# A change to a kernel

A Trainium2 kernel in raw Bass. Each change is traced through the code before it is run; then its result is given, and at the end why.

## The inputs

From the reference program:

~~~python
kernel_name = 'mk_sandwich_d1_jaxref_r4_d31c33'
~~~

The reference program's inputs, by name, type and shape:

~~~text
L0_attn_x: float32 [1, 2048, 1024]
L0_attn_Wq: float32 [1024, 1024]
L0_attn_Wkv: float32 [1024, 512]
L0_attn_Wo: float32 [1024, 1024]
L0_attn_bo: float32 [1024]
L0_ffn_gate_Wq: int32 [2752, 512]
L0_ffn_up_Wq: int32 [2752, 512]
L0_ffn_down_Wq: int32 [1024, 1376]
L0_ffn_gate_scale: float32 [2752, 16]
L0_ffn_gate_zero: float32 [2752, 16]
L0_ffn_up_scale: float32 [2752, 16]
L0_ffn_up_zero: float32 [2752, 16]
L0_ffn_down_scale: float32 [1024, 43]
L0_ffn_down_zero: float32 [1024, 43]
~~~

## The kernel

This version passes the check below. Parts that the changes do not touch are left out, as marked.

~~~python
from contextlib import ExitStack
import concourse.bass as bass
from concourse import mybir
P = 128
BANK = 512
F32, F16, BF16, I32 = mybir.dt.float32, mybir.dt.float16, mybir.dt.bfloat16, mybir.dt.int32
ALU = mybir.AluOpType
ACT = mybir.ActivationFunctionType
AX = mybir.AxisListType
EPS = 1e-5
HEADS, GROUPS = 32, 8
QGROUP = 64
XS = 16.0
WS = 1024.0
QS = 16.0
CS = 64.0
HS = 16.0
MS = QS * QS
MASKED = -1.0e30
LEAST = -3.0e38
def build_constants(nc, ident, identb, causal, ones, sem):
    zeroed, made = sem("consts_zeroed"), sem("consts_made")
    with nc.Block() as block:
        @block.gpsimd
        def _(pool):
            nc.gpsimd.memset(ident[:], 0.0)
            nc.gpsimd.memset(identb[:], 0.0)
            nc.gpsimd.memset(ones[:], 1.0)
            nc.gpsimd.memset(causal[:], 0.0).then_inc(zeroed, 1)
            pool.wait_ge(zeroed, 1)
            for m in (ident, identb):
                nc.gpsimd.affine_select(out=m[:], in_=m[:], compare_op=ALU.not_equal, fill=1.0, base=0,
                                        pattern=[[-1, P]], channel_multiplier=1)
            nc.gpsimd.affine_select(out=causal[:], in_=causal[:], compare_op=ALU.is_ge, fill=MASKED, base=0,
                                    pattern=[[-1, P]], channel_multiplier=1).then_inc(made, 1)
class RowNorm:
    def __init__(self, nc, ctx, sem, name, in_scale, out_scale):
        self.nc = nc
        self.keep, self.root_scale = in_scale ** -2, (in_scale / out_scale) ** 2
        sb = lambda n, s: ctx.enter_context(nc.sbuf_tensor(f"{name}_{n}", s, F32))
        self.stats, self.mv = sb("stats", [P, 2, 2, 6]), sb("mv", [P, 2, 2])
        self.var, self.root, self.rstd = sb("var", [P, 2]), sb("root", [P, 2]), sb("rstd", [P, 2])
        self.stats_done, self.stats_seen, self.aggr_done, self.var_done, self.root_done, self.rstd_done = (
            sem(f"{name}_{n}") for n in
            ("stats_done", "stats_seen", "aggr_done", "var_done", "root_done", "rstd_done"))
    def on_vector(self, dve, r, wait_source, source, target, done):
        nc = self.nc
        for s in range(2):
            wait_source(s)
            rows = source(s)
            half = rows.shape[-1] // 2
            nc.vector.bn_stats(self.stats[:, s, 0, :], rows[:, 0:half])
            nc.vector.bn_stats(self.stats[:, s, 1, :], rows[:, half:]).then_inc(self.stats_done, 1)
# ... lines 54 to 58 left out
        nc.vector.tensor_scalar(self.var[:], self.mv[:, :, 1], self.keep, EPS, ALU.mult, ALU.add
# ... lines 60 to 63 left out
        for s in range(2):
            nc.vector.tensor_scalar(target(s), source(s), self.mv[:, s, 0:1], self.rstd[:, s:s + 1],
                                    ALU.subtract, ALU.mult).then_inc(done, 1)
# ... lines 67 to 70 left out
def project_qk(nc, x, wq, wkv, ident, x_hi, x_lo, w_hi, w_lo, wv_hi, wv_lo, qk_hi, qk_lo, sem):
    T, D = x.shape
    KC = D // P
    QK = qk_hi.shape[0]
    NB, TILES, COLS = T // BANK, BANK // P, QK // P
# ... lines 76 to 78 left out
    assert COLS == 2 * RING
# ... lines 80 to 84 left out
    norm_done, turned, x_cut_hi, x_cut_lo = (sem("b_" + n) for n in ("norm_done", "turned", "x_cut_hi", "x_cut_lo"))
# ... lines 86 to 89 left out
    with ExitStack() as ctx:
        sb = lambda n, s, d=F32: ctx.enter_context(nc.sbuf_tensor("b_" + n, s, d))
        X, XN = sb("x", [P, TILES, D]), sb("xn", [P, TILES, D])
        W = sb("w", [P, WBUF, D + 2 * VC])
        HI, LO = sb("hi", [P, RING, BANK], F16), sb("lo", [P, RING, BANK], F16)
        norm = RowNorm(nc, ctx, sem, "b_norm", 1.0, XS)
        XT = ctx.enter_context(nc.psum_tensor("b_xt", [P, KC * P], F32))
        PS = ctx.enter_context(nc.psum_tensor("b_ps", [P, RING, BANK], F32))
# ... lines 98 to 102 left out
        def of_kind(ap, kind):
            return ap.rearrange("p (g two d) -> p two g d", two=2, g=GROUPS)[:, kind]
        def columns(w, wv, i, kind):
            return (wv[:, i, :] if kind else w[:, i, D:D + VC]).rearrange("p (g d) -> p g d", g=GROUPS)
# ... lines 107 to 114 left out
        def _(sp):
            def load_tile(b, s):
                sp.dma_start(X[:, s, :], x[bass.ds((TILES * b + s) * P, P), :]).then_inc(x_loaded[s], 16)
            def body(b, first, last):
# ... lines 119 to 122 left out
                for c in range(COLS):
                    r = c % RING
                    sp.wait_ge(hi_done, COLS * b + c + 1)
                    sp.dma_start(qk_hi[c * P:(c + 1) * P, bass.ds(b * BANK, BANK)], HI[:, r, :]
                                 ).then_inc(hi_stored[r], 16)
                    sp.wait_ge(lo_done, COLS * b + c + 1)
                    sp.dma_start(qk_lo[c * P:(c + 1) * P, bass.ds(b * BANK, BANK)], LO[:, r, :]
# ... lines 130 to 132 left out
            for i in range(KC):
                if i >= WBUF:
                    sp.wait_ge(w_cut_lo, 3 * (i - WBUF) + 3)
                sp.dma_start(W[:, i % WBUF, 0:D], wq[i * P:(i + 1) * P, :]).then_inc(w_loaded[i % WBUF], 16)
                sp.dma_start(W[:, i % WBUF, D:], wkv[i * P:(i + 1) * P, :]).then_inc(w_loaded[i % WBUF], 16)
# ... lines 138 to 142 left out
        def _(pe):
            def turn(b, s):
# ... lines 145 to 150 left out
                for c in range(KC):
                    last = nc.tensor.transpose(turned_rows(b, s)[:, c * P:(c + 1) * P], XN[:, s, c * P:(c + 1) * P], ident[:])
                last.then_inc(turned, 1)
            def column_chunk(b, c, k):
                wh, wl = (w[:, k, c * P:(c + 1) * P] for w in (w_hi, w_lo))
                xh, xl = (x[:, k, bass.ds(b * BANK, BANK)] for x in (x_hi, x_lo))
# ... lines 157 to 181 left out
        def _(act):
            def cut_tile(b, s):
                act.wait_ge(turned, TILES * b + s + 1)
# ... lines 185 to 202 left out
            for i in range(KC):
                act.wait_ge(w_loaded[i % WBUF], 32 * (i // WBUF) + 32)
                nc.scalar.activation(w_hi[:, i, 0:D], W[:, i % WBUF, 0:D], ACT.Copy, scale=WS).then_inc(w_cut_hi, 1)
                for kind in range(2):
                    nc.scalar.activation(columns(w_hi, wv_hi, i, kind), of_kind(W[:, i % WBUF, D:], kind),
# ... lines 208 to 210 left out
        def _(dve):
            def normalise_pair(b, pair):
                at = 2 * pair
                norm.on_vector(dve, 2 * b + pair, lambda s: dve.wait_ge(x_loaded[at + s], 16 * b + 16),
                               lambda s: X[:, at + s, :], lambda s: XN[:, at + s, :], norm_done)
# ... lines 216 to 219 left out
            def body(b, first, last):
                for c in range(COLS):
# ... lines 222 to 224 left out
                    nc.vector.scalar_tensor_tensor(LO[:, c % RING, :], PS[:, c % RING, :], out_scale,
                                                   HI[:, c % RING, :], ALU.mult, ALU.subtract).then_inc(lo_done, 1)
# ... lines 227 to 235 left out
            for i in range(KC):
                dve.wait_ge(w_cut_hi, 3 * i + 3)
                nc.vector.scalar_tensor_tensor(w_lo[:, i, 0:D], W[:, i % WBUF, 0:D], WS, w_hi[:, i, 0:D],
                                               ALU.mult, ALU.subtract).then_inc(w_cut_lo, 1)
                for kind in range(2):
                    nc.vector.scalar_tensor_tensor(
                        columns(w_lo, wv_lo, i, kind), of_kind(W[:, i % WBUF, D:], kind), WS, columns(w_hi, wv_hi, i, kind),
                        ALU.mult, ALU.subtract).then_inc(w_cut_lo, 1)
            all_blocks(dve, body)
def attend(nc, x_hi, x_lo, wv_hi, wv_lo, qk_hi, qk_lo, v_sb, ident, identb, causal, ones, c_hi, c_lo, sem):
    T = qk_hi.shape[1]
    D = c_hi.shape[1] * P
    HD = D // HEADS
    NT, NB, REP = T // P, T // BANK, HEADS // GROUPS
    TPB = BANK // P
    STACK = 3 * HD
    RING = 5
    HALF = BANK // 2
    exp_scale = float(HD) ** -0.5 / MS
    VC = wv_hi.shape[2]
    assert REP * HD == P and GROUPS % 2 == 0 and TPB == 4
    steps, last_of, first_of = [], {}, {}
    for b in range(NB):
        first_of[b] = len(steps)
        d = TPB * b
        steps += [(b, [(k, 0, BANK, 0)]) for k in range(d + 1)]
        steps.append((b, [(d + 1, P, 3 * P, 0), (d + 3, 3 * P, P, 3 * P)]))
        steps.append((b, [(d + 2, 2 * P, 2 * P, 0)]))
# ... lines 264 to 295 stand in the diff
        for a in range(first, last - 2, 2):
            sums += [(b, a, a + 1, 0, a + 3), (b, a, a + 1, 1, a + 4)]
        sums.append((b, last, None, 1, last + 1))
        sums += [(b, last - 2, last - 1, 0, last + 2), (b, last - 2, last - 1, 1, last + 2)]
    sums.sort(key=lambda e: e[4])
    SUMS = len(sums)
    pairs = sorted({(a, c) for _, a, c, _, _ in sums if c is not None})
    first_sum = {b: min(n for n, e in enumerate(sums) if e[0] == b) for b in range(NB)}
    last_sum = {b: max(n for n, e in enumerate(sums) if e[0] == b) for b in range(NB)}
    freed_by = {}
    for n, (_, a, c, _, _) in enumerate(sums):
        freed_by[a] = n
        if c is not None:
            freed_by[c] = n
    added = sem("c_added")
    part_added = sem("c_part_added")
    sums_done = sem("c_sums_done")
    stack_loaded = [sem(f"c_stack_loaded{p}") for p in range(2)]
    heads_loaded = [sem(f"c_heads_loaded{p}") for p in range(2)]
    max_stored = sem("c_max_stored")
    unit_done, maxed, max_done = sem("c_unit_done"), sem("c_maxed"), sem("c_max_done")
    turn_done, row_written = sem("c_turn_done"), sem("c_row_written")
    scores_done, exp_done, pv_done = sem("c_scores_done"), sem("c_exp_done"), sem("c_pv_done")
    ctx_read, sum_read, normed = sem("c_ctx_read"), sem("c_sum_read"), sem("c_normed")
    inverted, spread = sem("c_inverted"), sem("c_spread")
    v_product, v_done = sem("c_v_product"), sem("c_v_done")
    ctx_hi_done, ctx_lo_done, filled = sem("c_ctx_hi_done"), sem("c_ctx_lo_done"), sem("c_filled")
    EARLY = NT // 4
# ... lines 324 to 334 stand in the diff
        S2 = ps("s2", [P, 2, BANK])
        CTX, SUM = ps("ctx", [P, BANK]), ps("sum", [P, BANK])
        block = ctx.enter_context(nc.Block())
        def prob(g, s, lo, hi):
            slot = REP * ((STEPS * g + s) % RING)
            return PROB[:, slot:slot + REP, lo:hi]
        @block.sync
# ... lines 342 to 352 stand in the diff
                sp.dma_start(QH[:, buf, :], qk_hi[g * P:(g + 1) * P, :]).then_inc(heads_loaded[buf], 16)
# ... lines 354 to 397 stand in the diff
                    n = REP * (STEPS * g + s) + h
                    if n >= 2:
                        pe.wait_ge(exp_done, n - 1)
# ... lines 401 to 407 stand in the diff
                                                    start=False, stop=True)
                    last.then_inc(scores_done, 1)
            def products(g, s):
                b, parts = steps[s]
                pe.wait_ge(exp_done, REP * (STEPS * g + s + 1))
                if s == first_of[b] and NB * g + b:
                    pe.wait_ge(ctx_read, NB * g + b)
                for k, q, w, at in parts:
                    for h in range(REP):
                        last = nc.tensor.matmul(CTX[h * HD:(h + 1) * HD, q:q + w], v_sb[:, k, g * HD:(g + 1) * HD],
                                                prob(g, s, at, at + w)[:, h, :],
                                                start=(s == first_of[b]), stop=(s == last_of[b]))
                last.then_inc(pv_done, 1)
            def sums_after(g, s):
                for n, (b, a, c, half, place) in enumerate(sums):
                    if place != s:
# ... lines 424 to 430 stand in the diff
                        last = nc.tensor.matmul(SUM[h * HD:(h + 1) * HD, half * HALF:(half + 1) * HALF], ones[:],
                                                prob(g, a, at, at + HALF)[:, h, :],
                                                start=(n == first_sum[b]), stop=(n == last_sum[b]))
                    last.then_inc(sums_done, 1)
            def half_value_tile(i, half):
                if half == 0 and i >= 2:
                    pe.wait_ge(v_done, i - 1)
                KC = x_hi.shape[1]
                for k in range(half * KC // 2, (half + 1) * KC // 2):
                    xh, xl = (x[:, k, i * P:(i + 1) * P] for x in (x_hi, x_lo))
                    o = S2[:, i % 2, 0:VC]
                    nc.tensor.matmul(o, xh, wv_hi[:, k, :], start=(k == 0), stop=False)
                    nc.tensor.matmul(o, xh, wv_lo[:, k, :], start=False, stop=False)
                    last = nc.tensor.matmul(o, xl, wv_hi[:, k, :], start=False, stop=(k == KC - 1))
                if half:
                    last.then_inc(v_product, 1)
            halves = [(i, half) for i in range(NT) for half in range(2)]
# ... lines 448 to 480 stand in the diff
            products(GROUPS - 1, STEPS - 1)
            for s in range(STEPS, STEPS + 3):
                sums_after(GROUPS - 1, s)
        @block.scalar
        def _(act):
            for i in range(NT):
                act.wait_ge(v_product, i + 1)
                nc.scalar.activation(v_sb[:, i, :], S2[:, i % 2, 0:VC], ACT.Copy, scale=1.0 / (XS * WS)
                                     ).then_inc(v_done, 1)
            def read_context(g, b):
                n = NB * g + b
                act.wait_ge(pv_done, STEPS * g + last_of[b] + 1)
                if n >= 2:
                    act.wait_ge(normed, n - 1)
                nc.scalar.activation(C[:, b % 2, :], CTX[:, :], ACT.Copy, scale=CS).then_inc(ctx_read, 1)
            for g in range(GROUPS):
                for s in range(STEPS):
                    w = step_width[s]
                    if s >= RING:
                        act.wait_ge(sums_done, SUMS * g + freed_by[s - RING] + 1)
                    elif g:
                        act.wait_ge(sums_done, SUMS * (g - 1) + freed_by[s - RING + STEPS] + 1)
                    for h in range(REP):
                        act.wait_ge(scores_done, REP * (STEPS * g + s) + h + 1)
                        nc.scalar.activation(prob(g, s, 0, w)[:, h, :], S2[:, h % 2, 0:w], ACT.Exp,
                                             scale=exp_scale).then_inc(exp_done, 1)
                    for b in range(NB - 1):
                        if s == last_of[b] + 1:
                            read_context(g, b)
                    if g and s == 0:
                        read_context(g - 1, NB - 1)
# ... lines 512 to 537 stand in the diff
                    dve.wait_ge(sums_done, SUMS * g + last_sum[b] + 1)
                    nc.vector.transpose(ST[:, :], SUM[:, :]).then_inc(sum_read, 1)
                elif i == 1:
                    dve.wait_ge(sum_read, n + 1)
                    nc.vector.reciprocal(RT[:, :], ST[:, 0:BANK:HD]).then_inc(inverted, 1)
                elif i == 2:
                    dve.wait_ge(inverted, n + 1)
                    if n:
                        dve.wait_ge(normed, n)
                    nc.vector.transpose(R[:, :], RT[:].rearrange("p (c o) -> p c o", o=1)
                                        .broadcast_to([P, BANK // HD, HD])).then_inc(spread, 1)
                else:
                    if n >= 2:
                        dve.wait_ge(ctx_lo_done, n - 1)
# ... lines 552 to 567 stand in the diff
                        if 0 <= i < 4:
# ... lines 569 to 580 stand in the diff
        def _(pool):
            def cut_context(g, b):
                n = NB * g + b
                at = slice(b * BANK, (b + 1) * BANK)
                pool.wait_ge(normed, n + 1)
                nc.gpsimd.tensor_copy(c_hi[:, g, at], CN[:, b % 2, :]).then_inc(ctx_hi_done, 1)
                pool.wait_ge(ctx_hi_done, n + 1)
                nc.gpsimd.tensor_tensor(c_lo[:, g, at], CN[:, b % 2, :], c_hi[:, g, at], ALU.subtract
                                        ).then_inc(ctx_lo_done, 1)
            def add(g, a, c, lo, hi, shift):
                one, two = prob(g, a, lo, hi), prob(g, c, lo + shift, hi + shift)
                return nc.gpsimd.tensor_tensor(one, one, two, ALU.add)
            def add_pair(g, a, c):
                pool.wait_ge(pv_done, STEPS * g + a + 1)
                pool.wait_ge(exp_done, REP * (STEPS * g + c + 1))
                if len(steps[c][1]) == 1:
                    for half in range(2):
                        add(g, a, c, half * HALF, (half + 1) * HALF, 0).then_inc(added, 1)
                else:
                    b = steps[c][0]
                    add(g, a, c, P, HALF, -P).then_inc(added, 1)
                    add(g, a, c, HALF, BANK, -P).then_inc(part_added, 1)
                    pool.wait_ge(part_added, NB * g + b + 1)
                    add(g, a, c, 3 * P, BANK, 0).then_inc(added, 1)
            for g in range(GROUPS):
                cuts = {}
                for b in range(NB):
                    ready = last_of[b] + 6
                    if ready < STEPS:
                        cuts[min(a for a, _ in pairs if a + 2 >= ready)] = (g, b)
                    elif g:
                        cuts[min(a for a, _ in pairs if a + 2 >= ready - STEPS)] = (g - 1, b)
# ... lines 613 to 616 left out
            cut_context(GROUPS - 1, NB - 1)
def project_context(nc, c_hi, c_lo, wo, bo, x, x1_dram, ident, x2_hi, x2_lo, sem):
    KC, T = c_hi.shape[1], c_hi.shape[2]
    D = KC * P
    PAIRS = T // P // 2
# ... lines 622 to 625 left out
    norm_done, turned, hi_done, lo_done = sem("d_norm_done"), sem("d_turned"), sem("d_hi_done"), sem("d_lo_done")
    with ExitStack() as ctx:
        sb = lambda n, s, d=F32: ctx.enter_context(nc.sbuf_tensor("d_" + n, s, d))
        WO, BO = sb("wo", [P, 2, D]), sb("bo", [P, D])
        wo_hi, wo_lo = sb("wo_hi", [P, KC, D], F16), sb("wo_lo", [P, KC, D], F16)
        X, Y, X1, XN = (sb(n, [P, 2, D]) for n in ("x", "y", "x1", "xn"))
        y_norm = RowNorm(nc, ctx, sem, "d_y_norm", 1.0, 1.0)
        x_norm = RowNorm(nc, ctx, sem, "d_x_norm", 1.0, XS)
        YP = ctx.enter_context(nc.psum_tensor("d_yp", [P, 2, D], F32))
        XT = ctx.enter_context(nc.psum_tensor("d_xt", [P, 2, D], F32))
        raw = [t[:, s, :] for t in (WO, XN, X1, Y) for s in range(2)]
        assert len(raw) == KC
# ... lines 638 to 641 left out
        def _(sp):
            def load_rows(i):
                for s in range(2):
                    sp.dma_start(X[:, s, :], x[tokens(i, s), :]).then_inc(x_loaded[s], 16)
# ... lines 646 to 651 left out
            sp.dma_start(BO[:], bo.rearrange("(o n) -> o n", o=1).broadcast_to([P, D])).then_inc(bo_loaded, 16)
# ... lines 653 to 660 left out
        def _(pe):
            def product_chunk(i, s, k):
                ch, cl = (c[:, k, tokens(i, s)] for c in (c_hi, c_lo))
                for stat, w, a, z in ((ch, wo_hi, 1, 0), (ch, wo_lo, 0, 0), (cl, wo_hi, 0, 1)):
                    for n in range(0, D, BANK):
                        last = nc.tensor.matmul(YP[:, s, n:n + BANK], stat, w[:, k, n:n + BANK],
# ... lines 667 to 673 left out
            def turn(i):
                for s in range(2):
                    pe.wait_ge(norm_done, 2 * i + s + 1)
                    for c in range(KC):
                        last = nc.tensor.transpose(XT[:, s, c * P:(c + 1) * P], XN[:, s, c * P:(c + 1) * P],
                                                   ident[:])
                    last.then_inc(turned, 1)
# ... lines 681 to 695 left out
        def _(dve):
            def read_product(i, s):
                dve.wait_ge(y_product, 2 * i + s + 1)
                nc.vector.scalar_tensor_tensor(Y[:, s, :], YP[:, s, :], 1.0 / (CS * WS), BO[:],
                                               ALU.mult, ALU.add).then_inc(y_read, 1)
# ... lines 701 to 716 left out
            for k in range(KC):
                dve.wait_ge(wo_cut_hi, k + 1)
                nc.vector.scalar_tensor_tensor(wo_lo[:, k, :], raw[k], WS, wo_hi[:, k, :],
                                               ALU.mult, ALU.subtract).then_inc(wo_cut_lo, 1)
# ... lines 721 to 728 left out
        def _(act):
            def cut_turned(i):
                for s in range(2):
                    act.wait_ge(turned, 2 * i + s + 1)
# ... lines 733 to 745 left out
        def _(pool):
            def residual(i, first):
                for s in range(2):
# ... lines 749 to 752 left out
                    nc.gpsimd.tensor_tensor(X1[:, s, :], X[:, s, :], Y[:, s, :], ALU.add).then_inc(x1_done, 1)
# ... lines 754 to 756 left out
def gate_and_up(nc, x2_hi, x2_lo, quantised, ident, wd_hi, wd_lo, h_hi, h_lo, sem):
    KC, T = x2_hi.shape[1], x2_hi.shape[2]
    D = KC * P
    NB = T // BANK
    gate_q, up_q, down_q = (packed for packed, _, _ in quantised)
    inter = gate_q.shape[0]
    FULL, REST = inter // P, inter % P
    CHUNKS = FULL + (REST > 0)
    assert CHUNKS % 2 == 0 and 0 < REST and REST % QGROUP == 0 and NB == 4
    GROUPS_IN, GROUPS_MID = D // QGROUP, inter // QGROUP
# ... lines 767 to 771 left out
    turned, cut_hi, cut_lo = sem("e_turned"), sem("e_cut_hi"), sem("e_cut_lo")
# ... lines 773 to 776 left out
    with ExitStack() as ctx:
        sb = lambda n, s, d=F32: ctx.enter_context(nc.sbuf_tensor("e_" + n, s, d))
        scales = [sb(f"{n}_s", [P, CHUNKS, GROUPS_IN]) for n in ("gate", "up")] + [sb("down_s", [P, KC, GROUPS_MID])]
        zeros = [sb(f"{n}_z", [P, CHUNKS, GROUPS_IN]) for n in ("gate", "up")] + [sb("down_z", [P, KC, GROUPS_MID])]
        RAW, NIBBLES = sb("raw", [P, 2, D // 2], I32), sb("nibbles", [P, D], I32)
        W = sb("w", [P, 2, D])
        w_hi, w_lo = (sb(n, [P, 2, 2, KC, P], F16) for n in ("w_hi", "w_lo"))
        SILU, H = sb("silu", [P, 2, BANK]), sb("h", [P, 2, BANK])
        HH, HL = sb("hh", [P, 2, BANK], F16), sb("hl", [P, 2, BANK], F16)
        WT = ctx.enter_context(nc.psum_tensor("e_wt", [P, 2, D], F32))
        GP = ctx.enter_context(nc.psum_tensor("e_gp", [P, 2, BANK], F32))
        UP_ = ctx.enter_context(nc.psum_tensor("e_up", [P, 2, BANK], F32))
        block = ctx.enter_context(nc.Block())
        def number(chunk):
            return 2 * chunk[0] + chunk[1]
        def height(chunk):
            c = number(chunk)
# ... lines 794 to 803 left out
        def extent(kind, chunk):
            n = height(chunk)
            return (P, KC * n // 2) if kind == DOWN else (n, D // 2)
        def table(t, kind, chunk):
            n = height(chunk)
            if kind != DOWN:
                return t[kind][0:n, number(chunk), :].unsqueeze(2).broadcast_to([n, GROUPS_IN, QGROUP])
            at = bass.ds(number(chunk) * (P // QGROUP), n // QGROUP)
            return t[kind][:, :, at].unsqueeze(3).broadcast_to([P, KC, n // QGROUP, QGROUP])
        def grouped(ap, kind, chunk):
            rows, packed = extent(kind, chunk)
            flat = ap[0:rows, 0:2 * packed]
# ... lines 816 to 818 left out
        def turned_parts(kind, chunk):
            n, (_, slot) = height(chunk), weights(chunk, kind)
            if kind == DOWN:
                return WT[0:n, slot, :], wd_hi[0:n, number(chunk), :], wd_lo[0:n, number(chunk), :]
            at = (slice(None), kind, chunk[1], slice(None), slice(0, n))
            return WT[:, slot, :].rearrange("p (k i) -> p k i", i=P)[:, :, 0:n], w_hi[at], w_lo[at]
# ... lines 825 to 840 left out
        def _(sp):
            def load_tables(kind):
                for buf, src in ((zeros[kind], quantised[kind][2]), (scales[kind], quantised[kind][1])):
                    if kind == DOWN:
                        sp.dma_start(buf[:], src.rearrange("(k p) g -> p k g", p=P)).then_inc(tables_loaded[kind], 16)
                    else:
                        sp.dma_start(buf[:, 0:FULL, :], src[0:FULL * P, :].rearrange("(c p) g -> p c g", p=P)
                                     ).then_inc(tables_loaded[kind], 16)
                        sp.dma_start(buf[0:REST, FULL, :], src[FULL * P:, :]).then_inc(tables_loaded[kind], 16)
# ... lines 850 to 852 left out
            def load(chunk, kind):
                m, slot = weights(chunk, kind)
                n, c = height(chunk), number(chunk)
                rows, packed = extent(kind, chunk)
# ... lines 857 to 863 left out
            def multiply(chunk, coming):
                c, n = number(chunk), height(chunk)
                for b in range(NB):
                    if coming and b < 3:
                        load(coming, b)
                    for buf, done, dram, stored in ((HH, hi_done, h_hi, hi_stored), (HL, lo_done, h_lo, lo_stored)):
                        sp.wait_ge(done, NB * c + b + 1 + (FREE if done is lo_done else 0))
                        sp.dma_start(dram[bass.ds(c * P, n), b * BANK:(b + 1) * BANK], buf[0:n, b % 2, :]
# ... lines 872 to 881 left out
        def _(pe):
            def prepare(chunk, kind):
# ... lines 884 to 887 left out
                for k in range(KC):
                    if kind == DOWN:
                        last = nc.tensor.transpose(WT[0:n, slot, k * P:(k + 1) * P], W[:, slot, k * n:(k + 1) * n],
                                                   ident[:])
                    else:
                        last = nc.tensor.transpose(WT[:, slot, k * P:k * P + n], W[0:n, slot, k * P:(k + 1) * P],
                                                   ident[0:n, 0:n])
                last.then_inc(turned, 1)
            def multiply(chunk, coming):
                c, n, parity = number(chunk), height(chunk), chunk[1]
                for b in range(NB):
# ... lines 899 to 901 left out
                    tok = slice(b * BANK, (b + 1) * BANK)
# ... lines 903 to 914 left out
        def _(dve):
            dve.sem_inc(h_done, FREE)
            def unpack(chunk, kind):
                m, slot = weights(chunk, kind)
                rows, packed = extent(kind, chunk)
                wait_positive(dve, shifted, m)
                dve.wait_ge(raw_loaded[slot], 16 * (3 * chunk[0] + (3 * chunk[1] + kind) // 2 + 1))
                raw = RAW[0:rows, slot, 0:packed]
                pair = NIBBLES[0:rows, 0:2 * packed].rearrange("p (j two) -> p two j", two=2)
                nc.vector.tensor_scalar(pair[:, 0, :], raw, 4, 15, ALU.logical_shift_right, ALU.bitwise_and)
                nc.vector.tensor_scalar(pair[:, 1, :], raw, 15, None, ALU.bitwise_and).then_inc(unpacked, 1)
                wait_positive(dve, turned, m - 1)
# ... lines 927 to 929 left out
            def cut(chunk, kind):
                m, _ = weights(chunk, kind)
                psum, hi, lo = turned_parts(kind, chunk)
                dve.wait_ge(cut_hi, m + 1)
                nc.vector.scalar_tensor_tensor(lo, psum, WS, hi, ALU.mult, ALU.subtract).then_inc(cut_lo, 1)
            def multiply(chunk, coming):
                c, n = number(chunk), height(chunk)
                for b in range(NB):
# ... lines 938 to 942 left out
                    nc.vector.scalar_tensor_tensor(H[0:n, b % 2, :], UP_[0:n, b % 2, :], HS * in_scale,
                                                   SILU[0:n, b % 2, :], ALU.mult, ALU.mult).then_inc(h_done, 1)
# ... lines 945 to 948 left out
        def _(act):
            def prepare(chunk, kind):
                m, _ = weights(chunk, kind)
                psum, hi, lo = turned_parts(kind, chunk)
                act.wait_ge(turned, m + 1)
                nc.scalar.activation(hi, psum, ACT.Copy, scale=WS).then_inc(cut_hi, 1)
            def multiply(chunk, coming):
                c, n = number(chunk), height(chunk)
# ... lines 957 to 968 left out
        def _(pool):
# ... lines 970 to 974 left out
            def prepare(chunk, kind):
                m, slot = weights(chunk, kind)
                pool.wait_ge(shifted, m + 1)
                nc.gpsimd.tensor_tensor(grouped(W[:, slot], kind, chunk), grouped(W[:, slot], kind, chunk),
                                        table(scales, kind, chunk), ALU.mult).then_inc(scaled, 1)
            def multiply(chunk, coming):
                c, n = number(chunk), height(chunk)
# ... lines 982 to 989 left out
def project_down(nc, h_hi, h_lo, wd_hi, wd_lo, x1_dram, out, sem):
    CHUNKS, D = wd_hi.shape[1], wd_hi.shape[2]
    inter, T = h_hi.shape
# ... lines 993 to 996 left out
    part_loaded = [sem(f"f_part_loaded{part}") for part in range(2)]
# ... lines 998 to 1001 left out
    with ExitStack() as ctx:
        sb = lambda n, s, d=F32: ctx.enter_context(nc.sbuf_tensor("f_" + n, s, d))
        H_HI, H_LO = (sb(n, [P, 2, CHUNKS, BLOCK], F16) for n in ("h_hi", "h_lo"))
        X = sb("x", [P, 2, 2, D])
# ... lines 1006 to 1009 left out
        def rows(i, u):
            return bass.ds((2 * i + u) * BLOCK, BLOCK)
        @block.sync
        def _(sp):
            def load_first():
                for part, at in enumerate((slice(0, HALF), slice(HALF, FULL))):
                    for buf, src in ((H_HI, h_hi), (H_LO, h_lo)):
                        sp.dma_start(buf[:, 0, at, :], src[at.start * P:at.stop * P, rows(0, 0)]
                                     .rearrange("(c p) t -> p c t", p=P)).then_inc(part_loaded[part], 16)
                        if part:
                            sp.dma_start(buf[0:REST, 0, FULL, :], src[FULL * P:, rows(0, 0)]
                                         ).then_inc(part_loaded[part], 16)
                sp.dma_start(X[:, 0], x1_dram[rows(0, 0), :].rearrange("(s p) d -> p s d", p=P)
                             ).then_inc(x_loaded[0], 16)
            def load(i, u):
                for buf, src in ((H_HI, h_hi), (H_LO, h_lo)):
                    sp.dma_start(buf[:, u, 0:FULL, :], src[0:FULL * P, rows(i, u)].rearrange("(c p) t -> p c t", p=P)
                                 ).then_inc(h_loaded[u], 16)
                    sp.dma_start(buf[0:REST, u, FULL, :], src[FULL * P:, rows(i, u)]).then_inc(h_loaded[u], 16)
                sp.dma_start(X[:, u], x1_dram[rows(i, u), :].rearrange("(s p) d -> p s d", p=P)
                             ).then_inc(x_loaded[u], 16)
            def store(i, u):
                sp.wait_ge(added, 4 * i + 2 * u + 2)
                sp.dma_start(out[rows(i, u), :].rearrange("(s p) d -> p s d", p=P), Z[:, u]).then_inc(stored[u], 16)
# ... lines 1034 to 1044 left out
        def _(pe):
# ... lines 1046 to 1067 left out
        def _(dve):
# ... lines 1069 to 1079 left out
        def _(act):
# ... lines 1081 to 1083 left out
        def _(pool):
# ... lines 1085 to 1095 left out
def sandwich_layer(nc, x, wq, wkv, wo, bo, gate_q, up_q, down_q, gate_s, gate_z, up_s, up_z,
                   down_s, down_z, out):
    T, D = x.shape
    NT, KC = T // P, D // P
# ... lines 1100 to 1102 left out
    qk_hi, qk_lo = (nc.dram_tensor(n, (QK, T), F16).ap() for n in ("qk_hi", "qk_lo"))
    h_hi, h_lo = (nc.dram_tensor(n, (inter, T), F16).ap() for n in ("h_hi", "h_lo"))
    x1_dram = nc.dram_tensor("x1_dram", (T, D), F32).ap()
    with ExitStack() as whole:
        def sem(name):
            return whole.enter_context(nc.semaphore(name))
        def tensor(stack, name, shape, dtype, side="left"):
            return stack.enter_context(nc.sbuf_tensor(name, shape, dtype, side=side))
        ident, identb = tensor(whole, "ident", [P, P], F32), tensor(whole, "identb", [P, P], BF16)
        causal, ones = tensor(whole, "causal", [P, P], BF16), tensor(whole, "ones", [P, D // HEADS], F32)
        build_constants(nc, ident, identb, causal, ones, sem)
        with ExitStack() as context:
            c_hi, c_lo = (tensor(context, n, [P, KC, T], F16) for n in ("c_hi", "c_lo"))
            with ExitStack() as attention:
                v_sb = tensor(attention, "v_sb", [P, NT, VC], F32, "right")
                wv_hi, wv_lo = (tensor(attention, n, [P, KC, VC], F16, "right") for n in ("wv_hi", "wv_lo"))
                with ExitStack() as stage:
                    w_hi, w_lo = (tensor(stage, n, [P, KC, QK], F16) for n in ("w_hi", "w_lo"))
                    project_qk(nc, x, wq, wkv, ident, c_hi, c_lo, w_hi, w_lo, wv_hi, wv_lo, qk_hi, qk_lo, sem)
                attend(nc, c_hi, c_lo, wv_hi, wv_lo, qk_hi, qk_lo, v_sb, ident, identb, causal, ones, c_hi, c_lo, sem)
            ffn = whole.enter_context(ExitStack())
            x2_hi, x2_lo = (tensor(ffn, n, [P, KC, T], F16, "right") for n in ("x2_hi", "x2_lo"))
            project_context(nc, c_hi, c_lo, wo, bo, x, x1_dram, ident, x2_hi, x2_lo, sem)
        wd_hi, wd_lo = (tensor(whole, n, [P, -(-inter // P), D], F16) for n in ("wd_hi", "wd_lo"))
        gate_and_up(nc, x2_hi, x2_lo, ((gate_q, gate_s, gate_z), (up_q, up_s, up_z), (down_q, down_s, down_z)),
                    ident, wd_hi, wd_lo, h_hi, h_lo, sem)
# ... lines 1129 to 1133 left out
def kernel(**inputs):
# ... lines 1135 to 1140 left out
    for name in INPUTS:
# ... lines 1142 to 1145 left out
        args.append(nc.dram_tensor(name, a.shape, mybir.dt.from_np(a.dtype), kind="ExternalInput").ap())
    args.append(nc.dram_tensor("out", shape[1:], F32, kind="ExternalOutput").ap())
# ... lines 1148 to 1150 left out
~~~

## The check

Each version is built for the chip and then run in the instruction-level simulator with its race detector on. The run must end, and the outputs must be finite and agree with the reference within bounds. A version can fail by a data race, a semaphore race, a deadlock, NaN or inf, wrong values, a read of memory that it has not written, or a refusal by the build. The simulator fills memory that was never written with NaN and refuses most reads of bytes that still belong to an earlier tile.

## Change 1, to the kernel above

~~~diff
--- before.py
+++ after.py
@@ -264,32 +264,27 @@
         last_of[b] = len(steps) - 1
     STEPS = len(steps)
     step_width = [sum(w for _, _, w, _ in parts) for _, parts in steps]
-    TURN = STEPS - 3
-    tiles = [(t, u) for t in range(NT) for u in range(t // TPB + 1)]
-    UNITS = len(tiles)
-    def unit_width(tile):
-        t, u = tile
-        return min(BANK, (t + 1) * P - u * BANK)
-    waiting = {w: [tile for tile in tiles if unit_width(tile) == w] for w in range(P, BANK + P, P)}
-    early_in = [[] for _ in range(STEPS)]
-    late_in = [[] for _ in range(STEPS)]
-    light = [last_of[b] + d for b in range(NB - 1) for d in (3, 5)][:5]
-    for s in range(TURN):
-        if s in light:
-            if waiting[3 * P]:
-                late_in[s].append(waiting[3 * P].pop(0))
-                early_in[s].append(waiting[P].pop(0))
-            else:
-                late_in[s].append(waiting[2 * P].pop(0))
-                early_in[s].append(waiting[2 * P].pop(0))
-        elif s in (last_of[1], last_of[2]):
-            early_in[s].append(waiting[2 * P].pop(0))
-        if not late_in[s]:
-            late_in[s].append(waiting[BANK].pop(0))
-    assert not any(waiting.values()), waiting
-    units = [tile for s in range(STEPS) for tile in early_in[s] + late_in[s]]
-    assert sorted(units) == tiles
-    number = {tile: n for n, tile in enumerate(units)}
+    visits, complete = [], {}
+    for b in range(NB):
+        t = TPB * b
+        visits += [[(t + i, u, BANK, 0)] for u in range(b) for i in range(TPB)]
+        visits.append([(t + 3, b, BANK, 0)])
+        visits.append([(t + 2, b, 3 * P, 0), (t, b, P, 3 * P)])
+        if b % 2 == 0:
+            visits.append([(t + 1, b, 2 * P, 0), (t + TPB + 1, b + 1, 2 * P, 2 * P)])
+        complete[b] = len(visits) - 1
+    VISITS = len(visits)
+    assert sorted((t, u) for parts in visits for t, u, _, _ in parts) == [
+        (t, u) for t in range(NT) for u in range(t // TPB + 1)]
+    LEAD = 17
+    visit_in, turn_in = {}, {}
+    for v in range(LEAD, VISITS):
+        visit_in[v - LEAD] = (0, v)
+    for v in range(LEAD):
+        visit_in[STEPS - LEAD + v] = (1, v)
+    for b in range(NB):
+        s = next(s for s in range(STEPS) if visit_in.get(s, (0, 0))[1] == complete[b]) + 2
+        turn_in[s] = (visit_in[s - 2][0], b)
     sums = []
     for b in range(NB):
         first, last = first_of[b], last_of[b]
@@ -324,11 +319,11 @@
     with ExitStack() as ctx:
         sb = lambda n, s, d=F32: ctx.enter_context(nc.sbuf_tensor("c_" + n, s, d))
         ps = lambda n, s, d=F32: ctx.enter_context(nc.psum_tensor("c_" + n, s, d))
-        Q, K = sb("q", [STACK + 1, 2, REP, T], F16), sb("k", [STACK + 1, 2, T], F16)
+        Q, K = sb("q", [STACK + 1, 2, NB, REP, BANK], F16), sb("k", [STACK + 1, 2, T], F16)
         QH, KH = sb("qh", [P, 2, T], F16), sb("kh", [P, 2, T], F16)
         PROB = sb("prob", [P, RING * REP, BANK])
-        MAXES, NEGMAX = sb("maxes", [P, REP, NT, NB]), sb("negmax", [P, P])
-        MROW = sb("mrow", [NT * REP, P], F16)
+        MAXES, NEGMAX = sb("maxes", [P, 2, NB, REP, TPB, NB]), sb("negmax", [P, TPB * REP])
+        MROW = sb("mrow", [TPB * REP, P], F16)
         C, R, CN = sb("c", [P, 2, BANK]), sb("r", [P, BANK]), sb("cn", [P, 2, BANK])
         ST, RT = sb("st", [P, BANK]), sb("rt", [P, BANK // HD])
         S1 = ps("s1", [P, REP, BANK])
@@ -342,11 +337,13 @@
         def _(sp):
             def load_stack(g):
                 buf = g % 2
-                qrows, krows = slice(g * P, (g + 1) * P), slice(D + g * HD, D + (g + 1) * HD)
+                krows = slice(D + g * HD, D + (g + 1) * HD)
                 for row, (qs, ks) in enumerate(((qk_hi, qk_hi), (qk_lo, qk_hi), (qk_hi, qk_lo))):
                     part = slice(row * HD, (row + 1) * HD)
-                    sp.dma_start(Q[part, buf], qs[qrows, :].rearrange("(h d) t -> d h t", d=HD)
-                                 ).then_inc(stack_loaded[buf], 16)
+                    for h in range(REP):
+                        sp.dma_start(Q[part, buf, :, h, :],
+                                     qs[g * P + h * HD:g * P + (h + 1) * HD, :].rearrange("d (b t) -> d b t", t=BANK)
+                                     ).then_inc(stack_loaded[buf], 16)
                     sp.dma_start(K[part, buf], ks[krows, :]).then_inc(stack_loaded[buf], 16)
             def load_heads(g):
                 buf = g % 2
@@ -354,44 +351,71 @@
                 for h in range(REP):
                     sp.dma_start(KH[h * HD:(h + 1) * HD, buf, :], qk_hi[D + g * HD:D + (g + 1) * HD, :]
                                  ).then_inc(heads_loaded[buf], 16)
-            def store_maxima(g):
-                sp.wait_ge(row_written, g + 1)
-                sp.dma_start(Q[STACK:STACK + 1, g % 2].rearrange("o h (t q) -> o (h t) q", q=P),
+            def store_maxima(g, b):
+                sp.wait_ge(row_written, NB * g + b + 1)
+                sp.dma_start(Q[STACK:STACK + 1, g % 2, b].rearrange("o h (t q) -> o (h t) q", q=P),
                              MROW[:, :]).then_inc(max_stored, 16)
             load_heads(0)
             load_stack(0)
             load_heads(1)
-            store_maxima(0)
-            for g in range(GROUPS - 1):
+            for b in range(NB):
+                if complete[b] + 2 < LEAD:
+                    store_maxima(0, b)
+            for g in range(GROUPS):
                 if g:
                     sp.wait_ge(scores_done, REP * STEPS * g)
-                load_stack(g + 1)
-                if g < GROUPS - 2:
-                    sp.wait_ge(maxed, 2 * UNITS * (g + 1))
+                if g + 1 < GROUPS:
+                    load_stack(g + 1)
+                for s in sorted(turn_in):
+                    ahead, b = turn_in[s]
+                    if ahead == 0:
+                        store_maxima(g, b)
+                if g + 2 < GROUPS:
+                    sp.wait_ge(maxed, 2 * VISITS * (g + 1))
                     load_heads(g + 2)
-                store_maxima(g + 1)
-            sp.wait_ge(max_stored, 16 * GROUPS)
+                for s in sorted(turn_in):
+                    ahead, b = turn_in[s]
+                    if ahead == 1 and g + 1 < GROUPS:
+                        store_maxima(g + 1, b)
+            sp.wait_ge(max_stored, 16 * NB * GROUPS)
         @block.tensor
         def _(pe):
-            def unit(g, tile):
-                t, u = tile
-                n, buf = number[tile], g % 2
-                w = unit_width(tile)
-                diag = u == t // TPB
+            def visit(g, v):
+                buf, parts = g % 2, visits[v]
+                diagonal = [(t, u, w, at) for t, u, w, at in parts if u == t // TPB]
+                def buffer_free(half):
+                    if g or v:
+                        pe.wait_ge(maxed, 2 * (VISITS * g + v) - 1 + half)
+                for half in range(2) if diagonal else ():
+                    buffer_free(half)
+                    for h in (2 * half, 2 * half + 1):
+                        for i, (t, u, w, at) in enumerate(diagonal):
+                            nc.tensor.matmul(S1[:, h, at + w - P:at + w], identb[:], causal[:],
+                                             start=(i == 0), stop=False)
                 for half in range(2):
-                    if g or n:
-                        pe.wait_ge(maxed, 2 * (UNITS * g + n) - 1 + half)
+                    if not diagonal:
+                        buffer_free(half)
                     for h in (2 * half, 2 * half + 1):
                         rows = slice(h * HD, (h + 1) * HD)
-                        last = nc.tensor.matmul(S1[:, h, 0:w], QH[rows, buf, t * P:(t + 1) * P],
-                                                KH[rows, buf, u * BANK:u * BANK + w], start=True, stop=not diag)
-                    if diag:
-                        for h in (2 * half, 2 * half + 1):
-                            last = nc.tensor.matmul(S1[:, h, w - P:w], identb[:], causal[:], start=False, stop=True)
+                        for i, (t, u, w, at) in enumerate(diagonal):
+                            query, key = QH[rows, buf, t * P:(t + 1) * P], KH[rows, buf, u * BANK:u * BANK + w]
+                            last = nc.tensor.matmul(S1[:, h, at + w - P:at + w], query, key[:, w - P:w],
+                                                    start=False, stop=(i == len(diagonal) - 1))
+                        for t, u, w, at in parts:
+                            query, key = QH[rows, buf, t * P:(t + 1) * P], KH[rows, buf, u * BANK:u * BANK + w]
+                            free = w - P if diagonal else w
+                            if free:
+                                last = nc.tensor.matmul(S1[:, h, at:at + free], query, key[:, 0:free],
+                                                        start=True, stop=True)
                     last.then_inc(unit_done, 1)
-            def turn_maxima(g):
-                pe.wait_ge(max_done, g + 1)
-                nc.tensor.transpose(S1[:, 0, 0:P], NEGMAX[:, :], ident[:]).then_inc(turn_done, 1)
+            def turn_maxima(g, b):
+                n = NB * g + b
+                pe.wait_ge(max_done, n + 1)
+                v = VISITS * g + complete[b] + 2
+                pe.wait_ge(maxed, min(2 * v - 1, 2 * VISITS * GROUPS))
+                nc.tensor.transpose(S1[0:TPB * REP, 0, 0:P], NEGMAX[:, :], ident[:]).then_inc(turn_done, 1)
+            def after_turn(g, b):
+                pe.wait_ge(row_written, NB * g + b + 1)
             def scores(g, s, heads):
                 b, parts = steps[s]
                 for h in heads:
@@ -401,7 +425,7 @@
                     for k, q, w, at in parts:
                         diag = k >= TPB * b
                         last = nc.tensor.matmul(S2[:, h % 2, at:at + w], K[:, g % 2, k * P:(k + 1) * P],
-                                                Q[:, g % 2, h, b * BANK + q:b * BANK + q + w],
+                                                Q[:, g % 2, b, h, q:q + w],
                                                 start=True, stop=not diag)
                         if diag:
                             last = nc.tensor.matmul(S2[:, h % 2, at:at + P], causal[:], identb[:],
@@ -424,7 +448,9 @@
                         continue
                     if n == first_sum[b] and NB * g + b:
                         pe.wait_ge(sum_read, NB * g + b)
-                    if c is not None:
+                    if c is None:
+                        pe.wait_ge(exp_done, REP * (STEPS * g + a + 1))
+                    else:
                         pe.wait_ge(added, 2 * (len(pairs) * g + pairs.index((a, c))) + half + 1)
                     at = 0 if c is None else half * HALF
                     for h in range(REP):
@@ -448,33 +474,43 @@
             for _ in range(2 * EARLY):
                 half_value_tile(*halves.pop(0))
             pe.wait_ge(heads_loaded[0], 80)
-            for tile in units:
-                unit(0, tile)
-                if halves:
+            for v in range(LEAD):
+                for b in range(NB):
+                    if v == complete[b] + 2:
+                        turn_maxima(0, b)
+                        after_turn(0, b)
+                visit(0, v)
+                for _ in range(min(2, len(halves))):
                     half_value_tile(*halves.pop(0))
-            turn_maxima(0)
+            assert not halves
             pe.wait_ge(v_done, NT)
             for g in range(GROUPS):
                 more = g + 1 < GROUPS
-                pe.wait_ge(stack_loaded[g % 2], 96 * (g // 2 + 1))
-                pe.wait_ge(max_stored, 16 * (g + 1))
+                pe.wait_ge(stack_loaded[g % 2], 48 * (REP + 1) * (g // 2 + 1))
                 if more:
                     pe.wait_ge(heads_loaded[(g + 1) % 2], 80 * ((g + 1) // 2 + 1))
                 for s in range(STEPS):
+                    for b in range(NB):
+                        if s == first_of[b]:
+                            pe.wait_ge(max_stored, 16 * (NB * g + b + 1))
+                    ahead, v = visit_in.get(s, (GROUPS, 0))
+                    turned = turn_in.get(s)
+                    if turned and g + turned[0] < GROUPS:
+                        turned = (g + turned[0], turned[1])
+                    else:
+                        turned = None
                     scores(g, s, (0, 1))
                     if s:
                         products(g, s - 1)
                     elif g:
                         products(g - 1, STEPS - 1)
-                    if more:
-                        for tile in early_in[s]:
-                            unit(g + 1, tile)
+                    if turned:
+                        turn_maxima(*turned)
                     scores(g, s, (2, 3))
-                    if more:
-                        for tile in late_in[s]:
-                            unit(g + 1, tile)
-                        if s == TURN:
-                            turn_maxima(g + 1)
+                    if turned:
+                        after_turn(*turned)
+                    if g + ahead < GROUPS:
+                        visit(g + ahead, v)
                     if g:
                         sums_after(g - 1, s + STEPS)
                     sums_after(g, s)
@@ -512,26 +548,37 @@
             read_context(GROUPS - 1, NB - 1)
         @block.vector
         def _(dve):
-            def unit(g, tile):
-                t, u = tile
-                n = UNITS * g + number[tile]
+            def visit(g, v):
                 for half in range(2):
-                    dve.wait_ge(unit_done, 2 * n + half + 1)
                     heads = slice(2 * half, 2 * half + 2)
-                    nc.vector.tensor_reduce(MAXES[:, heads, t, u], S1[:, heads, 0:unit_width(tile)],
-                                            AX.X, ALU.max).then_inc(maxed, 1)
-            def join_maxima(g):
-                dve.wait_ge(maxed, 2 * UNITS * (g + 1))
-                if g:
-                    dve.wait_ge(turn_done, g)
-                nc.vector.tensor_reduce(NEGMAX[:, 0:NT * REP], MAXES[:].rearrange("p h t u -> p (h t) u"),
+                    dve.wait_ge(unit_done, 2 * (VISITS * g + v) + half + 1)
+                    for t, u, w, at in visits[v]:
+                        last = nc.vector.tensor_reduce(MAXES[:, g % 2, t // TPB, heads, t % TPB, u],
+                                                       S1[:, heads, at:at + w], AX.X, ALU.max)
+                    last.then_inc(maxed, 1)
+            def join_maxima(g, b):
+                n = NB * g + b
+                dve.wait_ge(maxed, 2 * (VISITS * g + complete[b] + 1))
+                if n:
+                    dve.wait_ge(turn_done, n)
+                nc.vector.tensor_reduce(NEGMAX[:, :], MAXES[:, g % 2, b, :, :, 0:b + 1]
+                                        .rearrange("p h t u -> p (h t) u"),
                                         AX.X, ALU.max, negate=True).then_inc(max_done, 1)
-            def write_maxima(g):
-                if g:
-                    dve.wait_ge(max_stored, 16 * g)
-                dve.wait_ge(turn_done, g + 1)
-                nc.vector.tensor_scalar(MROW[:, :], S1[0:NT * REP, 0, 0:P], 1.0 / MS, None, ALU.mult
+            def write_maxima(g, b):
+                n = NB * g + b
+                if n:
+                    dve.wait_ge(max_stored, 16 * n)
+                dve.wait_ge(turn_done, n + 1)
+                nc.vector.tensor_scalar(MROW[:, :], S1[0:TPB * REP, 0, 0:P], 1.0 / MS, None, ALU.mult
                                         ).then_inc(row_written, 1)
+            def ahead_of(g, v):
+                for b in range(NB):
+                    if v == complete[b] + 2:
+                        write_maxima(g, b)
+                visit(g, v)
+                for b in range(NB):
+                    if v == complete[b]:
+                        join_maxima(g, b)
             def invert_piece(g, b, i):
                 n = NB * g + b
                 if i == 0:
@@ -552,16 +599,11 @@
                     dve.wait_ge(ctx_read, n + 1)
                     dve.wait_ge(spread, n + 1)
                     nc.vector.tensor_tensor(CN[:, b % 2, :], C[:, b % 2, :], R[:], ALU.mult).then_inc(normed, 1)
-            nc.vector.memset(MAXES[:], LEAST)
-            nc.vector.memset(NEGMAX[:], 0.0)
             nc.vector.memset(K[STACK:STACK + 1, :, :], MS).then_inc(filled, 1)
             dve.wait_ge(filled, 1)
-            for tile in units:
-                unit(0, tile)
-            join_maxima(0)
-            write_maxima(0)
+            for v in range(LEAD):
+                ahead_of(0, v)
             for g in range(GROUPS):
-                more = g + 1 < GROUPS
                 for s in range(STEPS):
                     for b in range(NB):
                         i = s - last_of[b] - 3
@@ -569,12 +611,14 @@
                             invert_piece(g, b, i)
                         elif g and 0 <= i + STEPS < 4:
                             invert_piece(g - 1, b, i + STEPS)
-                    if more:
-                        for tile in early_in[s] + late_in[s]:
-                            unit(g + 1, tile)
-                        if s == TURN:
-                            join_maxima(g + 1)
-                            write_maxima(g + 1)
+                    if s in turn_in and g + turn_in[s][0] < GROUPS:
+                        write_maxima(g + turn_in[s][0], turn_in[s][1])
+                    ahead, v = visit_in.get(s, (GROUPS, 0))
+                    if g + ahead < GROUPS:
+                        visit(g + ahead, v)
+                        for b in range(NB):
+                            if v == complete[b]:
+                                join_maxima(g + ahead, b)
             for i in range(4):
                 invert_piece(GROUPS - 1, NB - 1, i)
         @block.gpsimd
~~~

### Trace

1. The hunks, in the diff's order.
   - Scheduling: `units`, `early_in` and `late_in` go; `visits`, `complete`, `LEAD`, `visit_in` and `turn_in` come.
   - Buffers: Q becomes [97, 2, NB, REP, BANK]; MAXES [P, 2, NB, REP, TPB, NB]; NEGMAX has 16 columns; MROW has 16 rows.
   - Sync: four Q loads per stack row; `store_maxima(g, b)` per block; waits on `row_written`, `maxed`, `max_stored`.
   - Tensor: `visit` writes S1 banks 0 to 3; `turn_maxima(g, b)` and `after_turn` appear; scores index Q by block; `sums_after` gains an `exp_done` wait.
   - Tensor main loop: new prologue; `max_stored` waited at each `first_of[b]`; visits and turns placed per step.
   - Vector: `visit`, `join_maxima`, `write_maxima` per block; two memsets removed; new loop order.

2. Sizes. `gate_and_up` asserts NB == 4, so T = 2048, NT = 16, TPB = 4. HD = D / 32 and REP·HD = P with REP = 4, so HD = 32 and STACK = 96. Block b has 4b + 3 steps: 3, 7, 11, 15. STEPS = 36, `first_of` = 0, 3, 10, 21 and `last_of` = 2, 9, 20, 35.

3. Visits by hand. Block 0: three visits (0 to 2), complete 2. Block 1: four full, then two: 3 to 8, complete 8. Block 2: eight full, then three: 9 to 19, complete 19. Block 3: twelve full, then two: 20 to 33, complete 33. VISITS = 34. The (t, u) assertion holds: tiles 5 and 13 ride along with blocks 0 and 2.

4. Placement with `LEAD = 17`. `visit_in[v - LEAD] = (0, v)` fills steps 0 to 16 with visits 17 to 33. `visit_in[STEPS - LEAD + v] = (1, v)` fills steps 19 to 35 with visits 0 to 16 of the next group. Steps 17 and 18 have no visit. `turn_in`: block 0 at 23 (ahead 1), block 1 at 29 (ahead 1), block 2 at 4 (ahead 0), block 3 at 16 + 2 = 18 (ahead 0).

5. Sync and DMA. A stack load makes 3·(4 + 1) transfers, 240 counts; the wait is 48·5 = 240 per use of the buffer. Prologue stores are for complete + 2 < 17, blocks 0 and 1, which match the prologue turns. Is the Q ones-row overwritten while being read? The stores for group g + 1 follow `sp.wait_ge(scores_done, REP * STEPS * g)`, which covers group g − 1, the last user of that half. Closed.

6. MAXES without its memset. Could `join_maxima` read an unwritten word? It reads `MAXES[:, g % 2, b, :, :, 0:b + 1]`, and every tile t of block b has visits u = 0 to b, none after `complete[b]`; the wait `2 * (VISITS * g + complete[b] + 1)` covers them. The h and t strides are 16 and 4, so "(h t)" merges. NEGMAX is wholly written, 16 columns, and the transpose fills 16 rows of S1, which `write_maxima` reads. No unwritten byte.

7. Diagonal accumulation in S1. Does a later `start=True` spoil a diagonal sum? For visit 1, head h: causal into columns 256:384 with start, causal into 384:512 without, whose bits the first clear left unset, so it overwrites; then the two query-key products accumulate; only afterwards does the free part (0:256) use `start=True`. The Trainium skill's PSUM page says that flag clears bits and not data, so the finished columns keep their values.

8. Prologue turns. At v = 4, `turn_maxima(0, 0)` waits `max_done` ≥ 1 and maxed ≥ 2·4 − 1 = 7. Visits 0 to 3 have been issued by then and give up to 8. The seventh increment is half 0 of visit 3, the last reader of bank 0 before the transpose lands there. Vector reaches `write_maxima` at v = 4 after visits 0 to 3. At v = 10 the wait is 19, with 20 available. Both satisfied.

9. Main loop, g = 0, s = 4. `turn_maxima(0, 2)`: v = 21, wait 41. Visits 17 to 20 were issued at steps 0 to 3, so maxed reaches 42. Vector's `write_maxima` at s = 4 stands before its visit 21, which matches PE's order. Satisfied.

10. g = 0, s = 18. `turned` = (0, 3), since 0 + 0 < 8. In `turn_maxima(0, 3)`, n = 3 and `max_done` ≥ 4 is met after visit 33's join. Then `v = VISITS * g + complete[b] + 2` = 35, and `pe.wait_ge(maxed, min(2 * v - 1, 2 * VISITS * GROUPS))` is min(69, 544) = 69. Can maxed reach 69 by then? It is incremented only in Vector's `visit`, once per half: `last.then_inc(maxed, 1)`. PE has issued visits 0 to 33 of group 0, no more: steps 17 and 18 hold none, and (1, 0) is at step 19. That gives 34·2 = 68.

11. Could the 69th increment come without PE moving on? It needs `unit_done` ≥ 2·34 + 1 = 69, raised by PE's `visit(1, 0)`, which stands after this wait in PE's own stream. Vector meanwhile, at s = 18, sits in `write_maxima(0, 3)` on `turn_done` ≥ 4, which the blocked transpose would raise. PE waits for Vector's maxed, Vector for PE's turn. The clamp at 544 helps only g = 7, where 2·(238 + 35) − 1 = 545 is cut to 544. Nothing else adds to maxed, so the stop is certain on every schedule.

12. Remaining places, briefly. `max_stored` at `first_of` 0, 3, 10 asks 16, 32, 48, and the stores for blocks 0, 1, 2 precede. MROW is rewritten only after `max_stored` ≥ 16n, so one store is in flight at a time. The 24 remaining value halves drain within 17 visits at two each, so `assert not halves` holds. The added `exp_done` wait for a lone sum asks for a step already issued. No earlier fault is seen.

13. Weighing. Memory order, accumulation and shapes close on the printed lines; the single fault is the wait for 69 where only 68 can arrive, in group 0 at step 18. It is deterministic and does not depend on omitted lines. The forecast is that the kernel stops there, with Tensor and Vector waiting on each other.

Verdict before the run: it deadlocks (chance of passing: 3 in 100).

### Result

The version deadlocked.

~~~text
DeadlockException: Deadlock detected!
simulate(): machine quiescent with 28 timeline(s) still parked — deadlock:
  core 0 I-11688: parked on SemWait { wait: SyncWait { sync_type: semaphore, id: 148, ant_name: Some("c_scores_done"), wait_mode: sem_ge_imm, wait_value: Some(75), wait_reg: None }, receive_overhead_ns: 8 }
  core 0 I-14394: parked on SemWait { wait: SyncWait { sync_type: semaphore, id: 146, ant_name: Some("c_turn_done"), wait_mode: sem_ge_imm, wait_value: Some(4), wait_reg: None }, receive_overhead_ns: 7 }
[cut]
~~~

## Trying a fix

Steps 10 and 11 found this. c_turn_done at 4 is `write_maxima(0, 3)`; c_scores_done at 75 is 4·18 + 3, head 2 of step 18, issued after the turn. The message is cut before c_maxed. The turn must wait for the last visit issued, never beyond VISITS.

~~~diff
--- before.py
+++ after.py
@@ -412,6 +412,6 @@
                 n = NB * g + b
                 pe.wait_ge(max_done, n + 1)
-                v = VISITS * g + complete[b] + 2
-                pe.wait_ge(maxed, min(2 * v - 1, 2 * VISITS * GROUPS))
+                v = VISITS * g + min(complete[b] + 2, VISITS)
+                pe.wait_ge(maxed, 2 * v - 1)
                 nc.tensor.transpose(S1[0:TPB * REP, 0, 0:P], NEGMAX[:, :], ident[:]).then_inc(turn_done, 1)
             def after_turn(g, b):
~~~

Block 3 now waits for 67 of the 68 increments in group 0, and for 543 of 544 in group 7. That count is half 0 of visit 33, the last reader of bank 0 before the transpose. Blocks 0 to 2 keep their waits, and the next visit still follows `after_turn`. The risk is a fault that the stop hid, in later block turns, buffer reuse across groups or values; the printed order shows none, so passing is likely. Chance of passing: 88 in 100.

The patched version passed the check.

The pass confirms that the wait for 69 was the fault and that nothing behind it fails in the simulator; the patched version was not run on a chip. The patch cures the stop and gives up no part of the change. For block 3 the new wait is redundant: `join_maxima` waits for all the group's `maxed` counts before it raises `max_done`. The other blocks keep a count that orders the transpose after Vector's reduction of half 0 of visit `complete[b] + 1`.

## Why change 1 failed

The rule comes from the code: a wait needs increments that do not sit behind that wait. The formula `complete[b] + 2` assumes that one more visit is issued between a block's join and its turn, which block 3 does not have.

Before the change `turn_maxima(g)` waited only for `max_done`, and its join waited for `2 * UNITS * (g + 1)`, so the target never reached into the next group. A chip would hang too (not run); the Trainium skill's hang page names unsatisfiable semaphore waits as a usual cause.

The trace in hindsight. Steps 10 and 11 decided it, and the run stopped at the group and step that they name. Step 5 errs in "Q ones-row": row STACK of Q receives the maxima from `MROW`, and the constant row is `K[STACK:STACK + 1, :, :]`, set to MS; its ordering argument still holds. The patched version's pass supports the closings of steps 5 to 9 and 12 in the simulator only.

To carry over. When a rescheduled loop computes a semaphore target from "the next" visit, work out that target for the last visit of a group and check that none of the needed increments depends on work that stands behind the wait, including across steps left without a visit.
